# A change to a kernel

A Trainium2 kernel in raw Bass for eight cores. Each change is traced through the code before it is run; then its result is given, and at the end why.

## The inputs

From the reference program:

~~~python
kernel_name = 'mk_prb_d1_jaxref_2048_a8fe0f'
def setup_inputs(seed: int = 0):
    np.random.seed(seed)
    _w = jnp.asarray
    def _L0_attn_setup():
        import jax, jax.numpy as jnp
        import numpy as np
        D_MODEL = 2048
        N_HEADS = 16
        D_K = D_MODEL // N_HEADS
        EPS = 1e-06
        key = jax.random.key(seed)
        ks = jax.random.split(key, 9)
        s = 1.0 / np.sqrt(D_MODEL)
        return {'x': jax.random.normal(ks[0], (4, 4096, D_MODEL), dtype=jnp.float32), 'Wq': jax.random.normal(ks[1], (D_MODEL, D_MODEL), dtype=jnp.float32) * s, 'bq': jnp.zeros((D_MODEL,), dtype=jnp.float32), 'Wk': jax.random.normal(ks[2], (D_MODEL, D_MODEL), dtype=jnp.float32) * s, 'bk': jnp.zeros((D_MODEL,), dtype=jnp.float32), 'Wv': jax.random.normal(ks[3], (D_MODEL, D_MODEL), dtype=jnp.float32) * s, 'bv': jnp.zeros((D_MODEL,), dtype=jnp.float32), 'Wo': jax.random.normal(ks[4], (D_MODEL, D_MODEL), dtype=jnp.float32) * s, 'bo': jnp.zeros((D_MODEL,), dtype=jnp.float32)}
    _L0_attn_in = _L0_attn_setup()
    def _L0_ffn_setup():
        import jax, jax.numpy as jnp
        import numpy as np
        HIDDEN = 2048
        INTER = 5504
        LUT_SIZE = 16
        def _ghost_linear(x, idx, lut):
            w = lut[idx]
            return jnp.einsum('bsh,oh->bso', x, w)
        key = jax.random.key(seed)
        k_x, k_lut, k_g, k_u, k_d = jax.random.split(key, 5)
        x = jax.random.normal(k_x, (2, 4096, HIDDEN), dtype=jnp.float32)
        lut = jax.random.normal(k_lut, (LUT_SIZE,), dtype=jnp.float32) * 0.02
        gate_idx = jax.random.randint(k_g, (INTER, HIDDEN), 0, LUT_SIZE, dtype=jnp.int32)
        up_idx = jax.random.randint(k_u, (INTER, HIDDEN), 0, LUT_SIZE, dtype=jnp.int32)
        down_idx = jax.random.randint(k_d, (HIDDEN, INTER), 0, LUT_SIZE, dtype=jnp.int32)
        return {'x': x, 'lut': lut, 'gate_idx': gate_idx, 'up_idx': up_idx, 'down_idx': down_idx}
    _L0_ffn_in = _L0_ffn_setup()
    _d = {
        "L0_attn_x": _L0_attn_in["x"],
        "L0_attn_Wq": _L0_attn_in["Wq"],
        "L0_attn_bq": _L0_attn_in["bq"],
        "L0_attn_Wk": _L0_attn_in["Wk"],
        "L0_attn_bk": _L0_attn_in["bk"],
        "L0_attn_Wv": _L0_attn_in["Wv"],
        "L0_attn_bv": _L0_attn_in["bv"],
        "L0_attn_Wo": _L0_attn_in["Wo"],
        "L0_attn_bo": _L0_attn_in["bo"],
        "L0_ffn_lut": _L0_ffn_in["lut"],
        "L0_ffn_gate_idx": _L0_ffn_in["gate_idx"],
        "L0_ffn_up_idx": _L0_ffn_in["up_idx"],
        "L0_ffn_down_idx": _L0_ffn_in["down_idx"],
    }
    _x0 = _d["L0_attn_x"]
    _d["L0_attn_x"] = jax.random.normal(jax.random.fold_in(jax.random.key(seed), 1), (2, 4096, 2048), dtype=_x0.dtype)
    del _x0
    return _d
~~~

## The kernel

This version passes the check below. Parts that the changes do not touch are left out, as marked.

~~~python
import contextlib
import numpy as np
import ml_dtypes
import concourse.bass as bass
import concourse.mybir as mybir
from concourse.bass_utils import run_bass_kernel_spmd
F32 = mybir.dt.float32
BF16 = mybir.dt.bfloat16
I8 = mybir.dt.int8
I32 = mybir.dt.int32
U16 = mybir.dt.uint16
U8 = mybir.dt.uint8
AF = mybir.ActivationFunctionType
ALU = mybir.AluOpType
D = 2048
# ... lines 16 to 18 left out
NT = 32
OT = 8
DC = 16
IC = 43
NG = 2 * IC
NK = 3 * IC
NU = 4 * NT
# ... lines 26 to 30 left out
def unit(u):
    if u < 32:
        return u % 8, u // 8
    return 8 + (u - 32) // 4, (u - 32) % 4
def first_unit(t):
    return t if t < OT else 32 + 4 * (t - OT)
def vec_pair(k):
# ... lines 38 to 44 stand in the diff
PL_ALL = PL0[NK]
# ... lines 46 to 55 stand in the diff
PL_D = [PL_G[-1] + 41 + 48 * q for q in range(4)]
NCH = WCH + IC
NEV = NCH - 8 - (WCH - 1) + 1
def tile_at(planes):
    return max(k for k in range(NK + 1) if PL0[k] <= planes)
PRE_K = [tile_at(PL_G[-1]) + d for d in (2, 8, 15, 22)]
GRP = [(0, 3), (3, 3), (6, 3), (9, 3), (12, 2), (14, 2)]
def build():
    nc = bass.Bass("TRN2", target_bir_lowering=False, dynamic_dma_scratch_size=4096)
    xb = nc.dram_tensor("xb", [S, D], F32, kind="ExternalInput").ap()
    wk = nc.dram_tensor("wk", [4, 128, DC * 512], F32, kind="ExternalInput").ap()
    wv = nc.dram_tensor("wv", [4, 128, DC * 512], F32, kind="ExternalInput").ap()
    wq = nc.dram_tensor("wq", [4, 128, DC * 512], F32, kind="ExternalInput").ap()
    wo = nc.dram_tensor("wo", [4, 128, WCH * 512], F32, kind="ExternalInput").ap()
    bk = nc.dram_tensor("bk", [128, D], F32, kind="ExternalInput").ap()
# ... lines 71 to 73 left out
    gidx = nc.dram_tensor("gidx", [NK, 128, D], I8, kind="ExternalInput").ap()
    lut16 = nc.dram_tensor("lut16", [1, 16], F32, kind="ExternalInput").ap()
    dkc = nc.dram_tensor("dkc", [128, NT], F32, kind="ExternalInput").ap()
    epc = nc.dram_tensor("epc", [128, OT], F32, kind="ExternalInput").ap()
    eye_in = nc.dram_tensor("eye_in", [128, 128], BF16, kind="ExternalInput").ap()
    y = nc.dram_tensor("y", [T, D], F32, kind="ExternalOutput").ap()
    wh = nc.dram_tensor("wh", [NK, 128, D], BF16, kind="Internal").ap()
    es = contextlib.ExitStack()
    with es:
        def sb(stack, name, shape, dt):
            return stack.enter_context(nc.sbuf_tensor(name, shape, dt))
        def ps(name, shape, dt):
            return es.enter_context(nc.psum_tensor(name, shape, dt))
        def sem(name):
            return es.enter_context(nc.semaphore(name))
        eye_sb = sb(es, "eye_sb", [128, 128], BF16)
        ones_r = sb(es, "ones_r", [1, 128], BF16)
        lut_s = sb(es, "lut_s", [1, 16], F32)
        lut_b = sb(es, "lut_b", [1, 16], BF16)
        lutw = sb(es, "lutw", [128, 16], BF16)
        patf = sb(es, "patf", [128, 16], F32)
        patm = sb(es, "patm", [128, 16], F32)
        patd = sb(es, "patd", [128, 16], F32)
        ebase = sb(es, "ebase", [128, 8], F32)
        sc8 = sb(es, "sc8", [128, 8], F32)
        bi8 = sb(es, "bi8", [128, 8], F32)
        dk_sb = sb(es, "dk_sb", [128, NT], F32)
# ... lines 101 to 107 stand in the diff
        epc_sb = sb(es, "epc_sb", [128, OT], F32)
        zz = sb(es, "zz", [128, 4], F32)
        hi7 = sb(es, "hi7", [128, 1], F32)
        lo7 = sb(es, "lo7", [128, 1], F32)
        swf = sb(es, "swf", [128, 1], F32)
        swi = sb(es, "swi", [128, 1], I32)
        swt = sb(es, "swt", [128, 1], I32)
        esO = contextlib.ExitStack()
        xown = sb(esO, "xown", [128, DC, T], BF16)
        esO.close()
        w3r = [sb(es, f"w3r{i}", [128, D], BF16) for i in range(NW3)]
        xoB = [sb(es, f"xo{i}", [128, 512], F32) for i in (4, 5, 6, 7)]
        gi = [sb(es, f"gi{i}", [128, D], I8) for i in range(2)]
        pln = [sb(es, f"pln{i}", [128, D], U16) for i in range(NS)]
        code7 = sb(es, "code7", [128, 512], I32)
        wdec = [sb(es, f"wdec{i}", [128, D], U16) for i in range(2)]
        esA = contextlib.ExitStack()
        wk_bf = sb(esA, "wk_bf", [128, 4, DC, 512], BF16)
        wv_bf = sb(esA, "wv_bf", [128, 4, DC, 512], BF16)
# ... lines 127 to 129 left out
        kbuf = [sb(esA, f"kbuf{i}", [128, 512], BF16) for i in range(2)]
        vbuf = [sb(esA, f"vbuf{i}", [128, 4, 129], BF16) for i in range(2)]
        bk_bf = sb(esA, "bk_bf", [128, D], BF16)
        ktmp = sb(esA, "ktmp", [128, 512], F32)
        esA.close()
        esS = contextlib.ExitStack()
        sb(esS, "pad_s0", [128, 3, DC, 512], BF16)
        xt12 = [sb(esS, f"xt{i}", [128, D], F32) for i in (1, 2)]
        sb(esS, "pad_s1", [128, 3, DC, 512], BF16)
        xt3 = sb(esS, "xt3", [128, D], F32)
        xn12 = [sb(esS, f"xn{i}", [128, D], BF16) for i in (1, 2)]
        esS.close()
        xts = [xt0] + xt12 + [xt3]
        xns = [xn0] + xn12
        esQ = contextlib.ExitStack()
        wq_bf = sb(esQ, "wq_bf", [128, 4, DC, 512], BF16)
# ... lines 146 to 171 left out
        kvb = [ps(f"kvb{i}", [128, 512], F32) for i in range(5)]
        pp = [ps(f"pp{i}", [128, 512], F32) for i in range(2)]
        with nc.psum_tensor("ps_t", [128, 8, 128], BF16) as ps_t:
            pass
        ps_o = ps("ps_o", [128, 512], F32)
# ... lines 177 to 182 stand in the diff
        s_eye = sem("s_eye")
        s_dk = sem("s_dk")
        s_bq = sem("s_bq")
        s_bk = sem("s_bk")
        s_bv = sem("s_bv")
        s_ep = sem("s_ep")
        s_cst = sem("s_cst")
        s_lb = sem("s_lb")
        s_lp = sem("s_lp")
# ... lines 192 to 197 stand in the diff
        s_var = sem("s_var")
# ... lines 199 to 204 stand in the diff
        s_kv = sem("s_kv")
        s_ke = sem("s_ke")
        s_ve = sem("s_ve")
        s_gi = [sem(f"s_gi{i}") for i in range(2)]
        s_e = sem("s_e")
        s_pl = sem("s_pl")
        s_mn = sem("s_mn")
        s_wh = [sem(f"s_wh{i}") for i in range(2)]
        s_kvs = sem("s_kvs")
        s_q = sem("s_q")
# ... lines 215 to 233 left out
        def x_slot(t):
            return t % 4 if t < OT else 0
        def x_round(t):
            return t // 4 + 1 if t < OT else 3 + (t - OT)
        def xn_slot(t):
            return t % 3 if t < OT else 0
        def xT(t, dc):
            if t < OT:
                return xown[:, dc, t * 128 : (t + 1) * 128]
            return xmid[t % 2][:, dc * 128 : (dc + 1) * 128]
        def xT_half(t, g):
            if t < OT:
                return xown[:, g * 8 : (g + 1) * 8, t * 128 : (t + 1) * 128]
            return xmid[t % 2][:, g * 1024 : (g + 1) * 1024].rearrange("p (a b) -> p a b", a=8)
        def dec_idx(eng, k):
            if k >= 2:
                eng.wait_ge(s_pl, PL0[k - 1])
                if vec_pair(k - 2):
                    eng.wait_ge(s_mn, 7 * (k - 2) + 1)
            eng.dma_start(out=gi[k % 2][:], in_=gidx[k, :, :]).then_inc(s_gi[k % 2], 16)
        def dec_out(eng, k):
            eng.wait_ge(s_mn, 7 * (k + 1))
            eng.dma_start(out=wh[k, :, :], in_=wdec[k % 2][:].bitcast(BF16)).then_inc(s_wh[k % 2], 16)
        act_at = [0, 0]
        def dec_act(scalar, upto):
            while PL0[act_at[0]] + act_at[1] < min(upto, PL_ALL):
                k, i = act_at
                if i == 0:
                    scalar.wait_ge(s_e, k + 1)
                if i == 0 and not vec_pair(k):
                    if k >= 2:
                        scalar.wait_ge(s_wh[k % 2], 16 * (k // 2))
                    out = wdec[k % 2]
                else:
                    n = 7 * k + i - (0 if vec_pair(k) else 1)
                    if n >= NS:
                        scalar.wait_ge(s_mn, n - NS + 1)
                    out = pln[n % NS]
                p = i if vec_pair(k) else (i + 7) % 8
                scalar.activation(out[:], gi[k % 2][:], AF.Abs, bias=bi8[:, p : p + 1],
                                  scale=sc8[:, p : p + 1]).then_inc(s_pl, 1)
                act_at[1] += 1
                if act_at[1] == act_planes(k):
                    act_at[0], act_at[1] = k + 1, 0
        def dec_code(vector, k):
            w32 = gi[k % 2][:].bitcast(I32)
            vector.wait_ge(s_gi[k % 2], 16 * (k // 2 + 1))
            vector.scalar_tensor_tensor(w32, w32, 4, w32, ALU.logical_shift_left, ALU.bitwise_or)
            vector.drain()
            vector.tensor_scalar(w32, w32, -0x1E1E1E1F, None, ALU.bitwise_and).then_inc(s_e, 1)
        def dec_pair(vector, k):
            w32 = gi[k % 2][:].bitcast(I32)
            vector.drain()
            vector.tensor_tensor(code7[:], w32, swi[:, 0:1].to_broadcast([128, 512]), ALU.bitwise_xor)
            vector.drain()
            if k >= 2:
                vector.wait_ge(s_wh[k % 2], 16 * (k // 2))
            vector.tensor_scalar(wdec[k % 2][:], code7[:].bitcast(U8), hi7[:, 0:1], lo7[:, 0:1],
                                 ALU.mult, ALU.max)
        dve_at = [0]
        def dec_dve(vector, upto):
            while dve_at[0] < 7 * NK:
                k, m = divmod(dve_at[0], 7)
                need = PL0[k] + m + (1 if vec_pair(k) else 2)
                if need > upto:
                    return
                if m == 2 and k + 1 < NK:
                    dec_code(vector, k + 1)
                if m == 4 and k + 1 < NK and vec_pair(k + 1):
                    dec_pair(vector, k + 1)
                vector.wait_ge(s_pl, need)
                if m > 0 or vec_pair(k):
                    vector.drain()
                vector.tensor_tensor(wdec[k % 2][:], wdec[k % 2][:], pln[(7 * k + m) % NS][:],
                                     ALU.min).then_inc(s_mn, 1)
                dve_at[0] += 1
        def ln_root(scalar, t):
            scalar.wait_ge(s_var, t + 1)
            scalar.activation(sdev[:], mv[:, 1:2], AF.Sqrt, bias=lneps[:, 0:1]).then_inc(s_sq, 1)
        def ln_stats(vector, t):
            x_t = xts[x_slot(t)]
            vector.wait_ge(s_x[x_slot(t)], 16 * x_round(t))
            for c in range(4):
                vector.bn_stats(st6[:, c, :], x_t[:, c * 512 : (c + 1) * 512])
# ... lines 318 to 354 stand in the diff
                lhs = kb[:, h4 * 128 : (h4 + 1) * 128]
                if h < 15:
                    i = tensor.matmul(kvb[h // 3][:, (h % 3) * 129 : (h % 3) * 129 + 129], lhs,
                                      vb[:, h4, :], start=st, stop=sp, skip_group_check=True)
                else:
                    tensor.matmul(kvb[0][:, 387:512], lhs, vb[:, h4, 0:125],
                                  start=st, stop=sp, skip_group_check=True)
                    i = tensor.matmul(kvb[1][:, 387:391], lhs, vb[:, h4, 125:129],
                                      start=st, stop=sp, skip_group_check=True)
            i.then_inc(s_kv, 1)
        def kv_evict(vector, h):
            vector.scalar_tensor_tensor(
                KV_sb[:, h, 0:128], bv_sb[:, h * 128 : (h + 1) * 128], ksum[:, h : h + 1],
                kvb[h // 3][:, (h % 3) * 129 : (h % 3) * 129 + 128], ALU.mult, ALU.add)
        def kv_evict_last(vector):
            vector.scalar_tensor_tensor(KV_sb[:, 15, 0:125], bv_sb[:, 1920:2045], ksum[:, 15:16],
                                        kvb[0][:, 387:512], ALU.mult, ALU.add)
            vector.scalar_tensor_tensor(KV_sb[:, 15, 125:128], bv_sb[:, 2045:2048], ksum[:, 15:16],
                                        kvb[1][:, 387:390], ALU.mult, ALU.add)
            vector.tensor_copy(KV_sb[:, :, 128], ksum[:])
        def o_mm(tensor, t, g):
# ... lines 376 to 378 left out
            elif t > 0:
# ... lines 380 to 385 left out
        def o_norm(vector, t, g):
# ... lines 387 to 391 left out
            vector.tensor_scalar(zz[:, 0:n], po[:, :, 128], epc_sb[:, t : t + 1], None, ALU.add)
            vector.drain()
            vector.reciprocal(zz[:, 0:n], zz[:, 0:n])
            vector.drain()
            if g == 0 and t > 0:
                vector.wait_ge(s_ot, 2 * t)
            vector.tensor_tensor(aO[:, h0 * 128 : (h0 + n) * 128].rearrange("p (a b) -> p a b", a=n),
                                 po[:, :, 0:128], zz[:, 0:n].unsqueeze(2).to_broadcast([128, n, 128]),
                                 ALU.mult).then_inc(s_oe, 1)
        def oT_pe(tensor, t, hf):
            tensor.wait_ge(s_oe, 6 * t + 5 + hf)
            for c in range(8):
                h = hf * 8 + c
                i = tensor.transpose(rbank[hf][:, c, :], aO[:, h * 128 : (h + 1) * 128], eye_sb[:])
# ... lines 406 to 412 left out
        def w3_wait(eng, n):
            q, ic = divmod(4 * n + 3, IC)
            if ic < IC - 8:
                eng.wait_ge(s_ch, NEV * q + ic + 3)
            else:
                eng.wait_ge(s_d, 8 * (q + 1))
        with nc.Block() as blk:
            @blk.sync
            def _(sync):
                sync.dma_start(out=lut_s[:], in_=lut16).then_inc(s_lut, 16)
                sync.dma_start(out=xts[0][:], in_=xb[0:128, :]).then_inc(s_x[0], 16)
                sync.dma_start(out=eye_sb[:], in_=eye_in).then_inc(s_eye, 16)
                sync.dma_start(out=dk_sb[:], in_=dkc).then_inc(s_dk, 16)
# ... lines 426 to 441 stand in the diff
                    ic, m = divmod(k, 2)
                    sync.wait_ge(s_wh[k % 2], 16 * (k // 2 + 1))
                    if k == 0:
                        sync.wait_ge(s_kvs, 1)
                    elif k >= 3:
                        p = k - 3
                        if p % 2 == 0:
# ... lines 449 to 451 left out
                    sync.dma_start(out=wring[k % 3][:], in_=wh[k, :, :]).then_inc(s_wr[k % 3], 16)
                n3 = 0
                for q in range(4):
# ... lines 455 to 466 left out
                    last = IC if q == 3 else NW3 + (q * IC + IC - 8 - 4) // 4
                    while n3 < last:
                        if n3 >= NW3:
                            w3_wait(sync, n3 - NW3)
                        k = NG + n3
                        sync.wait_ge(s_wh[k % 2], 16 * (k // 2 + 1))
                        sync.dma_start(out=w3r[n3 % NW3][:],
                                       in_=wh[k, :, :]).then_inc(s_w3[n3 % NW3], 16)
                        n3 += 1
                    for t in range(8):
                        sync.wait_ge(s_ye, 8 * q + t + 1)
# ... lines 478 to 482 left out
            def _(gpsimd):
                gpsimd.memset(ones_r[:], 1.0)
                gpsimd.memset(lneps[:], LN_EPS)
                for i in range(8):
                    gpsimd.memset(ebase[:, i : i + 1], float(32 * i if i < 4 else 32 * i - 256))
# ... lines 488 to 521 stand in the diff
                            for c in range(4):
                                gpsimd.dma_start(out=wq_bf[:, j, 4 * c : 4 * c + 4, :],
                                                 in_=wq[j, :, c * 2048 : (c + 1) * 2048]).then_inc(s_wq[j], 16)
                    if k == tile_at(PL_G[36]):
                        for i in range(2):
                            gpsimd.wait_ge(s_oT, 2 * OT)
                            gpsimd.dma_start(out=wos[i][:], in_=wo[0, :, i * 4096 : (i + 1) * 4096]).then_inc(s_wos[i], 16)
                    for q in range(4):
                        if k == PRE_K[q]:
# ... lines 531 to 540 left out
                            for t in range(8):
                                gpsimd.wait_ge(s_xo[t], 16 * (q + 1))
                                gpsimd.tensor_tensor(xo[t][:], xo[t][:], bo_q[:],
                                                     ALU.add).then_inc(s_pre, 1)
            @blk.scalar
            def _(scalar):
                scalar.wait_ge(s_lut, 16)
# ... lines 548 to 569 stand in the diff
                        dec_act(scalar, PL_G[ic] - (4, 2)[h2])
                        scalar.wait_ge(s_g, 2 * ic + h2 + 1)
# ... lines 572 to 575 left out
                    dec_act(scalar, PL_G[ic])
                dec_act(scalar, PL_ALL)
            @blk.vector
            def _(vector):
                vector.wait_ge(s_lp, 1)
                vector.tensor_copy(lutw[:], pp[0][:, 0:16])
                vector.drain()
                vector.tensor_copy(patf[:], lutw[:].bitcast(U16))
                vector.drain()
                vector.tensor_scalar(patm[:], patf[:], 2048.0, None, ALU.is_lt)
                vector.drain()
                vector.scalar_tensor_tensor(patd[:], patf[:], 32768.0, patm[:], ALU.subtract, ALU.mult)
                vector.drain()
                vector.tensor_tensor(patf[:], patf[:], patd[:], ALU.subtract)
                vector.drain()
                pr = patf[:].rearrange("p (a b) -> p a b", b=2)
                vector.tensor_tensor(sc8[:], pr[:, :, 0], pr[:, :, 1], ALU.add)
                vector.drain()
                vector.wait_ge(s_cst, 1)
                vector.tensor_tensor(bi8[:], sc8[:], ebase[:], ALU.mult)
                vector.drain()
                vector.scalar_tensor_tensor(bi8[:], bi8[:], -1.0, pr[:, :, 0], ALU.mult, ALU.subtract)
# ... lines 598 to 600 left out
                vector.drain()
                vector.tensor_copy(swi[:], swf[:])
                vector.drain()
                vector.scalar_tensor_tensor(swt[:], swi[:], 8, swi[:], ALU.logical_shift_left, ALU.bitwise_or)
                vector.drain()
                vector.scalar_tensor_tensor(swi[:], swt[:], 16, swt[:], ALU.logical_shift_left, ALU.bitwise_or)
                vector.drain()
                vector.tensor_scalar(swi[:], swi[:], -0x1F1F1F20, None, ALU.bitwise_or)
# ... lines 609 to 639 stand in the diff
                        dec_dve(vector, PL_A[u - 1] + 1)
                        if u >= 28 and p < NT:
                            if r == 0:
# ... lines 643 to 651 stand in the diff
                    vector.wait_ge(s_q, g + 1)
                    vector.tensor_scalar(QT[:, h, h2 * 512 : (h2 + 1) * 512], qbank[g % 3][:],
                                         bq_sb[:, h : h + 1], 0.0, ALU.add, ALU.max).then_inc(s_qe, 1)
                    if g == 0:
                        vector.wait_ge(s_kv, NU)
                        for b in range(5):
                            vector.tensor_copy(
                                ksum[:, 3 * b : 3 * b + 3],
                                kvb[b][:, 0:387].rearrange("p (a b) -> p a b", a=3)[:, :, 128])
                        vector.tensor_copy(ksum[:, 15:16], kvb[1][:, 390:391])
                        vector.drain()
                        vector.wait_ge(s_bv, 16)
                    elif g < 16:
                        kv_evict(vector, g - 1)
                    elif g == 16:
                        kv_evict_last(vector)
                        vector.drain().then_inc(s_kvs, 1)
                    dec_dve(vector, PL_Q[g])
                for ic in range(IC):
                    t, s = divmod(ic - 2, 4)
                    for h2 in range(2):
                        dec_dve(vector, PL_G[ic] - (3, 1)[h2])
                        vector.wait_ge(s_si, 2 * ic + h2 + 1)
                        vector.wait_ge(s_u, 2 * ic + h2 + 1)
                        vector.tensor_tensor(hT[:, ic, h2 * 512 : (h2 + 1) * 512], silu[h2][:],
                                             bank[(4 * ic + 2 + h2) % 6][:], ALU.mult).then_inc(s_h, 1)
                        if 0 <= t < OT:
# ... lines 679 to 682 left out
                for q in range(4):
                    dec_dve(vector, PL_D[q] if q < 3 else PL_ALL)
                    for t in range(8):
                        vector.wait_ge(s_d, 8 * q + t + 1)
                        vector.wait_ge(s_pre, 8 * q + t + 1)
                        vector.tensor_tensor(xo[t][:], dbank[t][:], xo[t][:], ALU.add).then_inc(s_ye, 1)
                        if t % 2:
                            dec_dve(vector, min(PL_D[q] + t, PL_ALL))
            @blk.tensor
            def _(tensor):
                tensor.wait_ge(s_lb, 1)
# ... lines 694 to 734 stand in the diff
                    if h % 4 == 0:
                        tensor.wait_ge(s_wq[j], 64)
# ... lines 737 to 743 stand in the diff
                            i = tensor.matmul(qbank[g % 3][:], wq_bf[:, j, dc, c0 : c0 + 128],
                                              xown[:, dc, h2 * 512 : (h2 + 1) * 512],
# ... lines 746 to 752 stand in the diff
                    for m in range(2):
                        k = 2 * ic + m
                        tensor.wait_ge(s_wr[k % 3], 16 * (k // 3 + 1))
                        for h2 in range(2):
# ... lines 757 to 762 left out
                            for dc in range(DC):
                                i = tensor.matmul(bank[g % 6][:], wring[k % 3][:, dc * 128 : (dc + 1) * 128],
                                                  xown[:, dc, h2 * 512 : (h2 + 1) * 512],
                                                  start=(dc == 0), stop=(dc == DC - 1))
                            i.then_inc(s_u if m else s_g, 1)
                            t, s = divmod(ic - 2, 4)
                            if m == 1 and 0 <= t < OT:
# ... lines 770 to 774 left out
                for q in range(4):
# ... lines 776 to 791 left out
                    for t in range(8):
                        if q == 0:
                            if t == 0:
                                tensor.wait_ge(s_oT, 2 * OT)
                            if t in (0, 1, 6, 7):
                                tensor.wait_ge(s_h, NG - 3 + (0, 1, 0, 0, 0, 0, 2, 3)[t])
                            elif t in (4, 5):
# ... lines 799 to 815 left out
def kernel(L0_attn_x, L0_attn_Wq, L0_attn_bq, L0_attn_Wk, L0_attn_bk,
# ... lines 817 to 820 left out
    def colblocks(w):
        wT = f32(np.asarray(w).T)
        return f32(wT.reshape(DC, 128, 4, 512).transpose(2, 1, 0, 3)).reshape(4, 128, DC * 512)
# ... lines 824 to 833 left out
    gidx = np.empty((NK, 128, D), np.int8)
# ... lines 835 to 866 left out
~~~

## The check

Each version is built for the chip and then run in the instruction-level simulator with its race detector on. The run must end, and the outputs must be finite and agree with the reference within bounds. A version can fail by a data race, a semaphore race, a deadlock, NaN or inf, wrong values, a read of memory that it has not written, or a refusal by the build. The simulator fills memory that was never written with NaN and refuses most reads of bytes that still belong to an earlier tile.

## Change 1, to the kernel above

~~~diff
--- before.py
+++ after.py
@@ -38,7 +38,7 @@
     return k % 2 == 1 or k >= K_MIX
 def act_planes(k):
     return 7 if vec_pair(k) else 8
-K_MIX = 40
+K_MIX = 54
 PL0 = [0]
 for _k in range(NK):
     PL0.append(PL0[-1] + act_planes(_k))
@@ -46,10 +46,12 @@
 def planes_by_unit():
     out, n = [], PL_PRO
     for u in range(NU):
-        n += 2 if u < 8 else (4 if u % 4 == 0 else 3)
+        if u >= 4:
+            n += 2 if u < 6 else (4 if u % 4 == 0 else 3)
         out.append(n)
     return out
-PL_PRO = 6
+PL_PRO = 10
+KS = 8
 PL_A = planes_by_unit()
 PL_Q = [PL_A[-1] + 25 * (g + 1) // 16 for g in range(2 * H)]
 PL_G = [PL_Q[-1] + 6 * (ic + 1) + (ic + 1) // 4 for ic in range(IC)]
@@ -101,7 +103,8 @@
         bq_sb = sb(es, "bq_sb", [128, H], F32)
         st6 = sb(es, "st6", [128, 4, 6], F32)
         mv = sb(es, "mv", [128, 2], F32)
-        rstd = sb(es, "rstd", [128, 1], F32)
+        rstd = sb(es, "rstd", [128, 2], F32)
+        nbias = sb(es, "nbias", [128, 2], F32)
         sdev = sb(es, "sdev", [128, 1], F32)
         lneps = sb(es, "lneps", [128, 1], F32)
         ksum = sb(es, "ksum", [128, H], F32)
@@ -177,6 +180,8 @@
         bank = kvb + pp
         qbank = [pp[0], ps_o, pp[1]]
         obank = [pp[1], ps_o]
+        kbank = [pp[0], kvb[2], kvb[3]]
+        ps_u = kvb[4][:].bitcast(BF16).rearrange("p (a b) -> p a b", a=8)
         rbank = [b[:].bitcast(BF16).rearrange("p (a b) -> p a b", a=8) for b in (pp[1], ps_o)]
         dbank = [kvb[4], pp[0], pp[1], ps_o, kvb[0], kvb[1], kvb[2], kvb[3]]
         s_lut = sem("s_lut")
@@ -192,6 +197,7 @@
         s_sc8 = sem("s_sc8")
         s_x = [sem(f"s_x{i}") for i in range(4)]
         s_wk0 = [sem(f"s_wk0{i}") for i in range(4)]
+        s_wv0 = [sem(f"s_wv0{i}") for i in range(4)]
         s_wk = [sem(f"s_wk{i}") for i in range(4)]
         s_wv = [sem(f"s_wv{i}") for i in range(4)]
         s_wq = [sem(f"s_wq{i}") for i in range(4)]
@@ -199,6 +205,9 @@
         s_sq = sem("s_sq")
         s_xn = sem("s_xn")
         s_t = sem("s_t")
+        s_rs = sem("s_rs")
+        s_xa = sem("s_xa")
+        s_xb = sem("s_xb")
         s_xe = sem("s_xe")
         s_k = sem("s_k")
         s_v = sem("s_v")
@@ -318,37 +327,122 @@
             vector.drain()
             vector.bn_aggr(mv[:], st6[:])
             vector.drain().then_inc(s_var, 1)
+        def ln_scale(vector, t):
+            vector.wait_ge(s_sq, t + 1)
+            if t >= 2:
+                vector.wait_ge(s_xn, 2 * (t - 1))
+            r = rstd[:, t % 2 : t % 2 + 1]
+            vector.reciprocal(r, sdev[:])
+            vector.drain()
+            vector.scalar_tensor_tensor(nbias[:, t % 2 : t % 2 + 1], mv[:, 0:1], -1.0, r,
+                                        ALU.mult, ALU.mult).then_inc(s_rs, 1)
+        def ln_norm_act(scalar, t):
+            x_t, xn = xts[x_slot(t)], xns[xn_slot(t)]
+            scalar.wait_ge(s_rs, t + 1)
+            if t >= 3:
+                scalar.wait_ge(s_t, 2 * (t - 2))
+            for g in range(2):
+                scalar.activation(xn[:, g * 1024 : (g + 1) * 1024],
+                                  x_t[:, g * 1024 : (g + 1) * 1024], AF.Identity,
+                                  bias=nbias[:, t % 2 : t % 2 + 1],
+                                  scale=rstd[:, t % 2 : t % 2 + 1]).then_inc(s_xn, 1)
+        def own_evict_a(scalar, t):
+            scalar.wait_ge(s_t, 2 * t + 1)
+            scalar.copy(xT_half(t, 0), ps_t[:]).then_inc(s_xa, 1)
+        def own_evict_b(vector, t):
+            vector.wait_ge(s_t, 2 * t + 2)
+            vector.tensor_copy(xT_half(t, 1), ps_u).then_inc(s_xb, 1)
+        def own_pe(tensor, t):
+            xn = xns[xn_slot(t)]
+            for g in range(2):
+                tensor.wait_ge(s_xn, 2 * t + g + 1)
+                if t:
+                    tensor.wait_ge(s_xb if g else s_xa, t)
+                for c in range(8):
+                    dc = g * 8 + c
+                    i = tensor.transpose((ps_u if g else ps_t)[:, c, :],
+                                         xn[:, dc * 128 : (dc + 1) * 128], eye_sb[:])
+                i.then_inc(s_t, 1)
         def ln_norm(vector, t):
             x_t, xn = xts[x_slot(t)], xns[xn_slot(t)]
             vector.wait_ge(s_sq, t + 1)
-            vector.reciprocal(rstd[:], sdev[:])
+            vector.reciprocal(rstd[:, 0:1], sdev[:])
             vector.drain()
-            if OT > t >= 3:
-                vector.wait_ge(s_t, 2 * (t - 2))
-            elif t >= OT:
-                vector.wait_ge(s_t, 2 * t)
+            vector.wait_ge(s_t, 2 * t)
             for g in range(2):
                 vector.tensor_scalar(xn[:, g * 1024 : (g + 1) * 1024],
                                      x_t[:, g * 1024 : (g + 1) * 1024],
                                      mv[:, 0:1], rstd[:, 0:1],
                                      ALU.subtract, ALU.mult).then_inc(s_xn, 1)
-        def xT_evict(vector, t, g):
-            vector.wait_ge(s_t, 2 * t + g + 1)
-            if t >= OT + 2:
-                vector.wait_ge(s_v, first_unit(t - 1))
-            vector.tensor_copy(xT_half(t, g), ps_t[:]).then_inc(s_xe, 1)
-        def xT_pe(tensor, t, g):
-            xn = xns[xn_slot(t)]
-            tensor.wait_ge(s_xn, 2 * t + g + 1)
-            if t or g:
-                tensor.wait_ge(s_xe, 2 * t + g)
+        def xT_evict(vector, p, g):
+            vector.wait_ge(s_t, 2 * p + g + 1)
+            if p >= OT + 2:
+                vector.wait_ge(s_v, first_unit(p - 1))
+            vector.tensor_copy(xT_half(p, g), ps_t[:]).then_inc(s_xe, 1)
+        def xT_pe(tensor, p, g):
+            xn = xns[xn_slot(p)]
+            tensor.wait_ge(s_xn, 2 * p + g + 1)
+            if p == OT and g == 0:
+                tensor.wait_ge(s_xa, OT)
+            else:
+                tensor.wait_ge(s_xe, 2 * (p - OT) + g)
             for c in range(8):
                 dc = g * 8 + c
                 i = tensor.transpose(ps_t[:, c, :], xn[:, dc * 128 : (dc + 1) * 128], eye_sb[:])
             i.then_inc(s_t, 1)
+        def k_mm(tensor, u):
+            t, j = unit(u)
+            if u < 8:
+                tensor.wait_ge(s_xa, t + 1)
+                tensor.wait_ge(s_xb, t + 1)
+                if u >= 3:
+                    tensor.wait_ge(s_ke, u - 2)
+            else:
+                tensor.wait_ge(s_ke, u)
+            if t >= OT and j == 0:
+                tensor.wait_ge(s_xe, 2 * (t - OT) + 2)
+            if t == 0 and j > 0:
+                tensor.wait_ge(s_wk[j], 64)
+            kb = kbank[u % 3] if u < 8 else pp[0]
+            for dc in range(DC):
+                if u == 0 and dc % 4 == 0:
+                    tensor.wait_ge(s_wk0[dc // 4], 16)
+                i = tensor.matmul(kb[:], xT(t, dc), wk_bf[:, j, dc, :],
+                                  start=(dc == 0), stop=(dc == DC - 1))
+            i.then_inc(s_k, 1)
+        def v_mm(tensor, u):
+            t, j = unit(u)
+            if t == 0 and j > 0:
+                tensor.wait_ge(s_wv[j], 64)
+            if u > 0:
+                tensor.wait_ge(s_ve, u)
+            for dc in range(DC):
+                if u == 0 and dc % 4 == 0:
+                    tensor.wait_ge(s_wv0[dc // 4], 16)
+                i = tensor.matmul(pp[1][:], xT(t, dc), wv_bf[:, j, dc, :],
+                                  start=(dc == 0), stop=(dc == DC - 1))
+            i.then_inc(s_v, 1)
+        def k_evict(vector, u):
+            t, j = unit(u)
+            kb = kbank[u % 3] if u < 8 else pp[0]
+            vector.wait_ge(s_k, u + 1)
+            vector.tensor_tensor(ktmp[:], kb[:], bk_bf[:, j * 512 : (j + 1) * 512], ALU.add)
+            vector.drain()
+            if u >= 2:
+                vector.wait_ge(s_kv, u - 1)
+            vector.tensor_scalar(kbuf[u % 2][:], ktmp[:], 0.0, dk_sb[:, t : t + 1],
+                                 ALU.max, ALU.mult).then_inc(s_ke, 1)
+        def v_evict(scalar, u):
+            scalar.wait_ge(s_v, u + 1)
+            if u >= 2:
+                scalar.wait_ge(s_kv, u - 1)
+            scalar.copy(vbuf[u % 2][:, :, 0:128],
+                        pp[1][:].rearrange("p (a b) -> p a b", a=4)).then_inc(s_ve, 1)
         def kv_mm(tensor, u):
             t, j = unit(u)
             kb, vb = kbuf[u % 2], vbuf[u % 2]
+            tensor.wait_ge(s_ke, u + 1)
+            tensor.wait_ge(s_ve, u + 1)
             for h4 in range(4):
                 h = 4 * j + h4
                 st, sp = t == 0, t == NT - 1
@@ -426,16 +520,18 @@
                 sync.dma_start(out=bq_sb[:], in_=bq).then_inc(s_bq, 16)
                 sync.dma_start(out=epc_sb[:], in_=epc).then_inc(s_ep, 16)
                 for t in range(1, NT):
-                    if t == 1:
-                        sync.wait_ge(s_wk0[3], 16)
-                    elif t == 2:
-                        sync.wait_ge(s_wv[0], 64)
+                    if t in (2, 3):
+                        sync.wait_ge(s_wk0[2 * t - 4], 16)
                     elif OT > t >= 4:
                         sync.wait_ge(s_xn, 2 * (t - 3))
                     elif t >= OT:
                         sync.wait_ge(s_xn, 2 * (5 if t == OT else t))
                     sync.dma_start(out=xts[x_slot(t)][:],
                                    in_=xb[t * 128 : (t + 1) * 128, :]).then_inc(s_x[x_slot(t)], 16)
+                    if t == OT:
+                        for k in range(KS):
+                            dec_idx(sync, k + 2)
+                            dec_out(sync, k)
                 sync.wait_ge(s_xn, 2 * NT)
                 sync.dma_start(out=bv_sb[:], in_=bv).then_inc(s_bv, 16)
                 for k in range(NG):
@@ -488,34 +584,35 @@
                 for i in range(2):
                     gpsimd.memset(vbuf[i][:, :, 128:129], 1.0)
                 gpsimd.drain().then_inc(s_cst, 1)
-                dec_idx(gpsimd, 0)
+                for k in range(2):
+                    dec_idx(gpsimd, k)
                 for c in range(4):
                     gpsimd.dma_start(out=wk_bf[:, 0, 4 * c : 4 * c + 4, :],
                                      in_=wk[0, :, c * 2048 : (c + 1) * 2048]).then_inc(s_wk0[c], 16)
-                dec_idx(gpsimd, 1)
-                gpsimd.dma_start(out=bk_bf[:], in_=bk).then_inc(s_bk, 16)
+                gpsimd.dma_start(out=bk_bf[:, 0:512], in_=bk[:, 0:512]).then_inc(s_bk, 16)
                 for c in range(4):
                     gpsimd.dma_start(out=wv_bf[:, 0, 4 * c : 4 * c + 4, :],
-                                     in_=wv[0, :, c * 2048 : (c + 1) * 2048]).then_inc(s_wv[0], 16)
+                                     in_=wv[0, :, c * 2048 : (c + 1) * 2048]).then_inc(s_wv0[c], 16)
+                for j in range(1, 4):
+                    if j == 1:
+                        gpsimd.wait_ge(s_k, 1)
+                    elif j == 3:
+                        gpsimd.wait_ge(s_xn, 2 * OT)
+                    for c in range(4):
+                        gpsimd.dma_start(out=wk_bf[:, j, 4 * c : 4 * c + 4, :],
+                                         in_=wk[j, :, c * 2048 : (c + 1) * 2048]).then_inc(s_wk[j], 16)
+                    if j == 1:
+                        gpsimd.dma_start(out=bk_bf[:, 512:2048], in_=bk[:, 512:2048]).then_inc(s_bk, 16)
+                    elif j == 3:
+                        gpsimd.wait_ge(s_t, 2 * OT)
+                    for c in range(4):
+                        gpsimd.dma_start(out=wv_bf[:, j, 4 * c : 4 * c + 4, :],
+                                         in_=wv[j, :, c * 2048 : (c + 1) * 2048]).then_inc(s_wv[j], 16)
                 kq = tile_at(PL_A[124])
-                for k in range(NK):
+                for k in range(KS, NK):
                     if k + 2 < NK:
                         dec_idx(gpsimd, k + 2)
                     dec_out(gpsimd, k)
-                    if k < 3:
-                        j = k + 1
-                        gpsimd.wait_ge(s_k, (2, 9, 9)[k])
-                        if j == 3:
-                            gpsimd.wait_ge(s_xn, 2 * OT)
-                        for c in range(4):
-                            gpsimd.dma_start(out=wk_bf[:, j, 4 * c : 4 * c + 4, :],
-                                             in_=wk[j, :, c * 2048 : (c + 1) * 2048]).then_inc(s_wk[j], 16)
-                        gpsimd.wait_ge(s_k, (4, 9, 11)[k])
-                        if j == 3:
-                            gpsimd.wait_ge(s_t, 2 * OT)
-                        for c in range(4):
-                            gpsimd.dma_start(out=wv_bf[:, j, 4 * c : 4 * c + 4, :],
-                                             in_=wv[j, :, c * 2048 : (c + 1) * 2048]).then_inc(s_wv[j], 16)
                     for j in range(4):
                         if k == kq + (0, 1, 1, 2)[j]:
                             gpsimd.wait_ge(s_k, 125 + j)
@@ -548,22 +645,38 @@
                 scalar.copy(lut_b[:], lut_s[:]).then_inc(s_lb, 1)
                 scalar.wait_ge(s_cst, 1)
                 ln_root(scalar, 0)
+                ln_norm_act(scalar, 0)
+                own_evict_a(scalar, 0)
                 scalar.wait_ge(s_sc8, 1)
-                dec_act(scalar, PL_PRO)
-                ln_root(scalar, 1)
-                for u in range(NU):
-                    t, j = unit(u)
+                for t in range(1, 5):
+                    dec_act(scalar, (2, 4, 5, 7)[t - 1])
+                    ln_root(scalar, t)
+                    dec_act(scalar, (3, 5, 6, 8)[t - 1])
+                    ln_norm_act(scalar, t)
+                    if t == 4:
+                        v_evict(scalar, 0)
+                    own_evict_a(scalar, t)
+                ln_root(scalar, 5)
+                dec_act(scalar, 9)
+                v_evict(scalar, 1)
+                ln_norm_act(scalar, 5)
+                v_evict(scalar, 2)
+                own_evict_a(scalar, 5)
+                dec_act(scalar, 10)
+                ln_root(scalar, 6)
+                v_evict(scalar, 3)
+                ln_norm_act(scalar, 6)
+                for u in range(4, NU):
                     if u > 28 and u % 4 == 1 and u < NU - 4:
                         dec_act(scalar, PL_A[u - 1] + 1)
                         ln_root(scalar, OT + (u - 28) // 4)
                     dec_act(scalar, PL_A[u])
-                    if u < 8 and t + 2 < OT:
-                        ln_root(scalar, t + 2)
-                    scalar.wait_ge(s_v, u + 1)
-                    if u >= 2:
-                        scalar.wait_ge(s_kv, u - 1)
-                    scalar.copy(vbuf[u % 2][:, :, 0:128],
-                                pp[1][:].rearrange("p (a b) -> p a b", a=4)).then_inc(s_ve, 1)
+                    v_evict(scalar, u)
+                    if u in (4, 5):
+                        own_evict_a(scalar, u + 2)
+                    if u == 4:
+                        ln_root(scalar, 7)
+                        ln_norm_act(scalar, 7)
                 dec_act(scalar, PL_Q[-1])
                 for ic in range(IC):
                     for h2 in range(2):
@@ -609,31 +722,40 @@
                 vector.drain().then_inc(s_sc8, 1)
                 dec_code(vector, 0)
                 ln_stats(vector, 0)
-                ln_norm(vector, 0)
-                for g in range(2):
-                    xT_evict(vector, 0, g)
-                dec_dve(vector, 4)
-                ln_stats(vector, 1)
-                ln_norm(vector, 1)
-                vector.wait_ge(s_bk, 16)
+                ln_scale(vector, 0)
+                own_evict_b(vector, 0)
                 vector.wait_ge(s_dk, 16)
-                for u in range(NU):
-                    t, j = unit(u)
-                    vector.wait_ge(s_k, u + 1)
-                    vector.tensor_tensor(ktmp[:], pp[0][:], bk_bf[:, j * 512 : (j + 1) * 512], ALU.add)
-                    vector.drain()
-                    if u >= 2:
-                        vector.wait_ge(s_kv, u - 1)
-                    vector.tensor_scalar(kbuf[u % 2][:], ktmp[:], 0.0, dk_sb[:, t : t + 1],
-                                         ALU.max, ALU.mult).then_inc(s_ke, 1)
+                for t in range(1, 5):
+                    ln_stats(vector, t)
+                    ln_scale(vector, t)
+                    dec_dve(vector, (3, 5, 6, 8)[t - 1])
+                    if t == 2:
+                        vector.wait_ge(s_bk, 16)
+                    if t in (2, 3):
+                        k_evict(vector, t - 2)
+                    own_evict_b(vector, t)
+                ln_stats(vector, 5)
+                k_evict(vector, 2)
+                ln_scale(vector, 5)
+                dec_dve(vector, 9)
+                k_evict(vector, 3)
+                own_evict_b(vector, 5)
+                ln_stats(vector, 6)
+                dec_dve(vector, 10)
+                ln_scale(vector, 6)
+                for u in range(4, NU):
+                    if u == 8:
+                        vector.wait_ge(s_bk, 32)
+                    k_evict(vector, u)
                     p, r = OT + (u - 28) // 4, (u - 28) % 4
-                    if u < 8:
-                        if t + 1 < OT:
-                            xT_evict(vector, t + 1, 0)
-                        if t + 2 < OT:
-                            ln_stats(vector, t + 2)
-                        if t + 1 < OT:
-                            xT_evict(vector, t + 1, 1)
+                    if u == 4:
+                        dec_dve(vector, PL_A[4] - 1)
+                        ln_stats(vector, 7)
+                        own_evict_b(vector, 6)
+                        ln_scale(vector, 7)
+                    elif u == 5:
+                        dec_dve(vector, PL_A[5] - 1)
+                        own_evict_b(vector, 7)
                     elif u >= 28 and p < NT and r >= 2:
                         xT_evict(vector, p, r - 2)
                     else:
@@ -643,9 +765,7 @@
                                 ln_stats(vector, p)
                             else:
                                 ln_norm(vector, p)
-                    dec_dve(vector, PL_A[u] - (2 if u < 8 else 0))
-                    if u < 8 and t + 2 < OT:
-                        ln_norm(vector, t + 2)
+                    dec_dve(vector, PL_A[u])
                 vector.wait_ge(s_bq, 16)
                 for g in range(2 * H):
                     h, h2 = divmod(g, 2)
@@ -694,41 +814,29 @@
                 tensor.wait_ge(s_cst, 1)
                 tensor.matmul(pp[0][:, 0:16], ones_r[:], lut_b[:], start=True, stop=True).then_inc(s_lp, 1)
                 tensor.wait_ge(s_eye, 16)
-                xT_pe(tensor, 0, 0)
-                xT_pe(tensor, 0, 1)
-                for u in range(NU):
-                    t, j = unit(u)
-                    if u == 0:
+                for t in range(4):
+                    own_pe(tensor, t)
+                    if t == 0:
                         tensor.wait_ge(s_sc8, 1)
-                    else:
-                        tensor.wait_ge(s_ke, u)
-                    if j == 0:
-                        tensor.wait_ge(s_xe, 2 * t + 2)
-                    if t == 0 and j > 0:
-                        tensor.wait_ge(s_wk[j], 64)
-                    for dc in range(DC):
-                        if u == 0 and dc % 4 == 0:
-                            tensor.wait_ge(s_wk0[dc // 4], 16)
-                        i = tensor.matmul(pp[0][:], xT(t, dc), wk_bf[:, j, dc, :],
-                                          start=(dc == 0), stop=(dc == DC - 1))
-                    i.then_inc(s_k, 1)
+                    k_mm(tensor, t)
+                v_mm(tensor, 0)
+                own_pe(tensor, 4)
+                v_mm(tensor, 1)
+                kv_mm(tensor, 0)
+                v_mm(tensor, 2)
+                kv_mm(tensor, 1)
+                own_pe(tensor, 5)
+                v_mm(tensor, 3)
+                kv_mm(tensor, 2)
+                for u in range(4, NU):
+                    k_mm(tensor, u)
                     p, r = OT + (u - 28) // 4, (u - 28) % 4
-                    if u < 8 and t + 1 < OT:
-                        xT_pe(tensor, t + 1, 0)
-                    elif u >= 28 and p < NT and r >= 2:
+                    if u >= 28 and p < NT and r >= 2:
                         xT_pe(tensor, p, r - 2)
-                    if t == 0:
-                        tensor.wait_ge(s_wv[j], 64)
-                    if u > 0:
-                        tensor.wait_ge(s_ve, u)
-                    for dc in range(DC):
-                        i = tensor.matmul(pp[1][:], xT(t, dc), wv_bf[:, j, dc, :],
-                                          start=(dc == 0), stop=(dc == DC - 1))
-                    i.then_inc(s_v, 1)
-                    if u < 8 and t + 1 < OT:
-                        xT_pe(tensor, t + 1, 1)
-                    if u > 0:
-                        kv_mm(tensor, u - 1)
+                    v_mm(tensor, u)
+                    kv_mm(tensor, u - 1)
+                    if u in (4, 5):
+                        own_pe(tensor, u + 2)
                 tensor.wait_ge(s_ke, NU)
                 for h in range(H):
                     j, c0 = h // 4, (h % 4) * 128
@@ -737,7 +845,7 @@
                     for h2 in range(2):
                         g = 2 * h + h2
                         if g == 1:
-                            tensor.wait_ge(s_xe, 2 * NT)
+                            tensor.wait_ge(s_xe, 2 * (NT - OT))
                         elif g >= 3:
                             tensor.wait_ge(s_qe, g - 2)
                         for dc in range(DC):
@@ -746,7 +854,6 @@
                                               start=(dc == 0), stop=(dc == DC - 1))
                         i.then_inc(s_q, 1)
                         if g == 0:
-                            tensor.wait_ge(s_ve, NU)
                             kv_mm(tensor, NU - 1)
                 tensor.wait_ge(s_kvs, 1)
                 for ic in range(IC):
~~~

### Trace

1. The diff, hunk by hunk.
- `K_MIX` 40→54, `PL_PRO` 10, `KS = 8`: plane counts and where they are consumed.
- `rstd` grows to [128, 2] and `nbias` is new, both tiny in SBUF. `kbank = [pp[0], kvb[2], kvb[3]]`; `ps_u` is a bf16 view of `kvb[4]`. New semaphores are `s_wv0`, `s_rs`, `s_xa`, `s_xb`.
- New helpers: `ln_scale`, `ln_norm_act`, `own_*`, `k_mm`, `v_mm`, `k_evict`, `v_evict`. `kv_mm` gains two waits.
- sync: x loads get new gates and the queue takes `dec_idx` 2..9 and `dec_out` 0..7.
- gpsimd: weight loads are hoisted, `bk_bf` is loaded by two DMAs on `s_bk`, and the loop starts at 8.
- scalar, vector and tensor: new prologue, loop from u=4, `s_xe` threshold now `2 * (NT - OT)`.

2. Do the borrowed banks meet the KV accumulation? `unit(u)` gives j=0 for u<8. `kv_mm` then writes heads 0..3, in `kvb[0]` and `kvb[1]`. Heads 6 and 7 (`kvb[2]`) first appear in `kv_mm(8)`, which waits `s_ke >= 9`; K unit 7 was the last user of `kvb[2]` and is evicted by then. `kvb[3]` is first written by `kv_mm(16)` and `kvb[4]` by `kv_mm(24)`, long after `own_evict_b(7)`. Nothing overlaps.

3. K bank reuse: u=3 writes `pp[0]` after `s_ke >= 1`, u=4 writes `kvb[2]` after `s_ke >= 2`, u=7 waits for 5. Each is exactly the eviction of u-3. At u=8 the wait is 8. The u=0 write follows `s_sc8`, which follows the read of `pp[0]` into `lutw`.

4. `ps_t` shares its place with `ps_o`. Scalar reads it for own tiles and `own_pe(t)` waits `s_xa >= t`. The first `xT_pe` (p=8, g=0) waits `s_xa >= 8`; p=8, g=1 waits `s_xe >= 1`; p=9, g=0 waits 2. `xT_evict` gives 48 increments in all, matching g==1's `2 * (NT - OT)` = 48 before `ps_o` is used. For `ps_u`, `s_xb >= t` serves.

5. LayerNorm state. `sdev`: `ln_root(t)` waits `s_var >= t+1`, incremented after `ln_scale(t-1)` in vector order, behind a drain. `mv`: in the vector order each `ln_scale(t)` precedes `ln_stats(t+1)`, including stats(5), scale(5), stats(6), scale(6), stats(7), scale(7). `rstd`/`nbias` slot t%2: `ln_scale(t)` waits `s_xn >= 2*(t-1)`, so tile t-2 is normalised. The reciprocal is drained before `nbias` reads it. `ln_norm(8)` rewrites `rstd[:, 0:1]` only after vector has passed `own_evict_b(7)` (`s_t >= 16`), which lies behind all sixteen scalar increments of `s_xn`. So the change of incrementing engine on `s_xn` is ordered too.

6. Overlaid SBUF. `pad_s0` is 48 KiB, so `xt1`/`xt2` lie on `wk_bf` block j=3; `xt3`, `xn1`, `xn2` lie on `wv_bf` block j=3. The j=3 loads wait `s_xn >= 16`, then `s_t >= 16`. Blocks 1 and 2 lie under the pads and have no earlier user. x reload for t=4 waits `s_xn >= 2`, t=7 waits 8, t=8 waits 10: each frees its slot.

7. Prologue, can it lock? PE: own 0, K0, own 1, K1, own 2, K2, own 3, K3 (`s_ke >= 1`, given by vector at t=2), V0, own 4. Scalar at t=4 normalises, evicts V0, then copies `ps_t`; this agrees. V1, KV0 give `s_kv` 1 for `k_evict(2)`; V2 needs `s_ve >= 2` from `v_evict(1)`; KV1 gives `s_kv` 2 for `k_evict(3)`; own 5 needs `ln_scale(5)`, which stands before `k_evict(3)`. V3, KV2 need `s_ve` 3, given. At u=4, KV3 needs `s_ke` 4 and `s_ve` 4, both in the prologue. Own 6 and own 7 meet their evictions at u=4 and u=5. No cycle.

8. Decode planes there. `dec_act` (3, 5, 6, 8) meets `dec_dve` (3, 5, 6, 8). Tile 0, m=6 needs plane 8, so `s_mn` reaches 7 at t=4. `dec_code(2)` sits at tile 1, m=2, needing plane 11, in u=4's `dec_dve(11)`. It waits for `dec_idx(2)`, issued by sync after the t=8 load (`s_xn >= 10`, `s_pl >= 8`), both met. `NS` is on a left-out line; a ring of two or more does not block these counts.

9. The `KS` split: sync issues out 0..7 and idx 2..9, gpsimd starts with idx 10 and out 8. idx 10 waits `s_pl >= PL0[9]`, and tile 8's planes followed its `s_gi` wait. Out 8 follows the use of `wdec[0]`, which waited `s_wh[0] >= 64`. Out 7 needs 60 planes, reached at u=20 (63), well before tile 9 is wanted. Handoff is ordered.

10. Later budgets: `PL_A[-1]` = 410, `PL_Q[-1]` = 460, `PL_G[-1]` = 728, `PL_ALL` = 930. Gate/up needs `PL0[86]` = 629. Down quarter 2 needs tiles below 119, `PL0[119]` = 860, against `PL_D[2]` = 865. `PRE_K` = 102, 108, 115, 122; q=0 needs `PL0[103]` = 748, against 769. It fits.

11. `s_bk`. Formerly one DMA. Now `bk_bf[:, 0:512]` adds 16, and after `gpsimd.wait_ge(s_k, 1)` and the wk j=1 loads, `bk_bf[:, 512:2048]` adds 16 to the same semaphore. Vector waits 16 at t=2 and 32 at u=8. Is the first DMA known complete before the second is issued? `s_k` 1 comes from `k_mm(0)`, which waits `s_wk0[0..3]`, `s_xa`, `s_xb`, `s_sc8`; none concerns `bk`. `s_wk0[3]` belongs to a DMA issued before the bk one, so its arrival says nothing of bk. Vector's wait for 16 gates nothing that gpsimd waits on before the second issue.

12. Does one queue order them? The Trainium skill's DMA page says that the sixteen engines finish independently and that two DMAs in flight sharing one semaphore can satisfy a lower threshold before the first has landed. So `wait_ge(s_bk, 16)` can be met by a mix of both DMAs' increments, and `k_evict(0)` may then read `bk_bf[:, 0:512]` early. The final 32 is a total and is sound.

13. Comparison with the other shared counters: `s_wk[j]` waits for the total 64, while `s_wk0` and `s_wv0` are one per chunk. `s_gi` and `s_wh` have a consumer wait before each next issue. `s_bk` alone has an intermediate threshold with an unordered second increment.

14. Weighing: banks, slots, overlays and the prologue order close. What remains is the partial wait on `s_bk`, a semaphore race by structure whatever the usual timing. The doubt is whether the check treats same-queue completions as ordered. The forecast is a semaphore race at vector's `wait_ge(s_bk, 16)`, with the data race on `bk_bf` as its consequence.

Verdict before the run: it fails with a semaphore race (chance of passing: 27 in 100).

### Result

The version failed with a semaphore race.

~~~text
SemaphoreRace: DVE (I-4231) waits for semaphore $104 s_bk >= 16, which can be met by Pool (I-688) (incremented it to 16) and also by Pool (I-698) (incremented it to 32): on hardware the wait may pass after either.
~~~

## Trying a fix

Steps 11 and 12 found it: I-4231 is vector's `wait_ge(s_bk, 16)`, I-688 the load of `bk_bf[:, 0:512]` (to 16), I-698 that of `bk_bf[:, 512:2048]` (to 32). The second issue must follow the first increment; Pool needs its own wait there.

~~~diff
--- before.py
+++ after.py
@@ -603,4 +603,5 @@
                                          in_=wk[j, :, c * 2048 : (c + 1) * 2048]).then_inc(s_wk[j], 16)
                     if j == 1:
+                        gpsimd.wait_ge(s_bk, 16)
                         gpsimd.dma_start(out=bk_bf[:, 512:2048], in_=bk[:, 512:2048]).then_inc(s_bk, 16)
                     elif j == 3:
~~~

With Pool waiting for 16, the second increment is ordered after the one that vector's wait counts, and the total stays 32 for the wait at u=8. The first load depends on nothing later in the Pool queue, so the new wait closes no cycle. The other split loads use totals or a semaphore per chunk. The remaining risk is a second fault in the rewritten prologue or in the decode handoff, which the first report may have hidden. Chance of passing: 85 in 100.

The patched version stopped with an error in the simulator.

~~~text
RuntimeError: Attempt to update semaphore #148 s_gi0 but it's being used by a software dma
~~~

### A second try, on top of the first

The `s_bk` race is no longer reported; another fault of the change now shows. The simulator refuses an update of semaphore #148, `s_gi0`, because a software DMA uses it. `dec_idx(gpsimd, 0)` increments `s_gi[0]` from Pool's software queue; the new `KS` loop then has sync issue `dec_idx(sync, 2)`, whose hardware-generated DMA increments the same semaphore. Tile 0's load has landed by then, since `dec_idx(2)` waits `s_pl >= PL0[1]`, so the claim likely outlasts the transfer. `s_wh` has the same slip reversed: sync issues outputs 0 to 7, Pool the rest. Each issuing path needs its own pair, and each wait the count of its pair. Sync makes four index loads and four outputs per parity, so Pool's later counts drop by four loads, or outputs. Moving every transfer to one queue would undo the `KS` split.

~~~diff
--- before.py
+++ after.py
@@ -216,8 +216,10 @@
         s_ve = sem("s_ve")
         s_gi = [sem(f"s_gi{i}") for i in range(2)]
+        s_gi_sp = [sem(f"s_gi_sp{i}") for i in range(2)]
         s_e = sem("s_e")
         s_pl = sem("s_pl")
         s_mn = sem("s_mn")
         s_wh = [sem(f"s_wh{i}") for i in range(2)]
+        s_wh_sp = [sem(f"s_wh_sp{i}") for i in range(2)]
         s_kvs = sem("s_kvs")
         s_q = sem("s_q")
@@ -255,4 +257,14 @@
                 return xown[:, g * 8 : (g + 1) * 8, t * 128 : (t + 1) * 128]
             return xmid[t % 2][:, g * 1024 : (g + 1) * 1024].rearrange("p (a b) -> p a b", a=8)
+        def gi_at(k):
+            if k < 2:
+                return s_gi[k % 2], 16
+            if k < KS + 2:
+                return s_gi_sp[k % 2], 16 * (k // 2)
+            return s_gi[k % 2], 16 * (k // 2 + 1 - KS // 2)
+        def wh_at(k):
+            if k < KS:
+                return s_wh_sp[k % 2], 16 * (k // 2 + 1)
+            return s_wh[k % 2], 16 * (k // 2 + 1 - KS // 2)
         def dec_idx(eng, k):
             if k >= 2:
@@ -260,8 +272,8 @@
                 if vec_pair(k - 2):
                     eng.wait_ge(s_mn, 7 * (k - 2) + 1)
-            eng.dma_start(out=gi[k % 2][:], in_=gidx[k, :, :]).then_inc(s_gi[k % 2], 16)
+            eng.dma_start(out=gi[k % 2][:], in_=gidx[k, :, :]).then_inc(gi_at(k)[0], 16)
         def dec_out(eng, k):
             eng.wait_ge(s_mn, 7 * (k + 1))
-            eng.dma_start(out=wh[k, :, :], in_=wdec[k % 2][:].bitcast(BF16)).then_inc(s_wh[k % 2], 16)
+            eng.dma_start(out=wh[k, :, :], in_=wdec[k % 2][:].bitcast(BF16)).then_inc(wh_at(k)[0], 16)
         act_at = [0, 0]
         def dec_act(scalar, upto):
@@ -272,5 +284,5 @@
                 if i == 0 and not vec_pair(k):
                     if k >= 2:
-                        scalar.wait_ge(s_wh[k % 2], 16 * (k // 2))
+                        scalar.wait_ge(*wh_at(k - 2))
                     out = wdec[k % 2]
                 else:
@@ -287,5 +299,5 @@
         def dec_code(vector, k):
             w32 = gi[k % 2][:].bitcast(I32)
-            vector.wait_ge(s_gi[k % 2], 16 * (k // 2 + 1))
+            vector.wait_ge(*gi_at(k))
             vector.scalar_tensor_tensor(w32, w32, 4, w32, ALU.logical_shift_left, ALU.bitwise_or)
             vector.drain()
@@ -297,5 +309,5 @@
             vector.drain()
             if k >= 2:
-                vector.wait_ge(s_wh[k % 2], 16 * (k // 2))
+                vector.wait_ge(*wh_at(k - 2))
             vector.tensor_scalar(wdec[k % 2][:], code7[:].bitcast(U8), hi7[:, 0:1], lo7[:, 0:1],
                                  ALU.mult, ALU.max)
@@ -537,5 +549,5 @@
                 for k in range(NG):
                     ic, m = divmod(k, 2)
-                    sync.wait_ge(s_wh[k % 2], 16 * (k // 2 + 1))
+                    sync.wait_ge(*wh_at(k))
                     if k == 0:
                         sync.wait_ge(s_kvs, 1)
@@ -566,5 +578,5 @@
                             w3_wait(sync, n3 - NW3)
                         k = NG + n3
-                        sync.wait_ge(s_wh[k % 2], 16 * (k // 2 + 1))
+                        sync.wait_ge(*wh_at(k))
                         sync.dma_start(out=w3r[n3 % NW3][:],
                                        in_=wh[k, :, :]).then_inc(s_w3[n3 % NW3], 16)
~~~

Every index and output semaphore now has one issuing path. Index tile 10 becomes the second load on Pool's `s_gi[0]` and waits for 32; output 8 is the first on `s_wh[0]` and waits for 16. The next load or output of a buffer still follows the consumer's wait, so no new race is expected. Four more semaphores should fit. The risks are a left-out wait on the old totals and a later fault not reached yet. Chance of passing: 84 in 100.

The patched version passed the check.

The run confirms both patches together: the `s_bk` wait, and one issuing path per semaphore for index loads and outputs. It was not run on a chip. The patch cures both faults and keeps the `KS` split. Pool's later loads now also stand behind the first bias load, an overlap given up, and four semaphores are added. No run tested the `s_wh` half alone, so its need is not proven. The first try said that the second issue must follow the first increment. Pool's own wait was not the only way: an issue ordered after vector's wait for 16 would have been safe as well.

## Why change 1 failed

The first rule comes from the Trainium skill's DMA page: up to sixteen engines post their increments independently, so two in-flight DMAs on one semaphore can fill a lower count early. A chip could then read unlanded `bk_bf` bytes; how often was not run. Before the change one DMA loaded all of `bk_bf`, so the threshold was the total.

The second rule comes from the simulator's message: a semaphore that a software DMA uses may not be updated from the other issuing path. The same page advises a dedicated semaphore for DMA that is 0 at first use. Before the change Pool issued every index load and every output, so each semaphore had one path. Ordering between the transfers, which the code does supply, is not enough. What a chip would do there was not run.

The trace in hindsight. The forecast was right for the version as first run, by the right cause. Step 11 decided it, by asking whether anything makes the first bias DMA complete before the second is issued. Step 12 added the rule of independent engine increments.

The tries then showed a second fault that the trace did not name. Step 9 followed the `KS` split and found the handoff ordered, which holds, but it did not ask which path increments each semaphore. Step 13 likewise looked at order alone. In the version with only the first patch, that second fault stopped the run.

Recounted: `PL_A[-1]` 410, `PL_Q[-1]` 460, `PL_G[-1]` 728, `PL_ALL` 930, `PL0[119]` 860, and 63 planes at u=20. All agree.

Step 8's remark on the size of `NS` rests on a left-out line. Step 14's doubt, whether completions from the same queue count as ordered, is settled for this wait: the checker does not take them so. The data race on `bk_bf` that step 14 expects as a consequence was not reported in any run.

To carry over. When one load is split into two DMAs that keep a single semaphore, look at every wait below the new total. The second DMA must be issued only after the first has completed or after that wait has passed, or else that wait is raised to the new total or gets a semaphore of its own. When DMAs move to another engine's queue, check also that no semaphore is incremented by both software and hardware DMAs.
